# A change to a kernel

A Trainium2 kernel in Tile. Each change is traced through the code before it is run; then its result is given, and at the end why.

## The inputs

From the reference program:

~~~python
kernel_name = 'mk_conv_preact_d2_conv_nchw768_32eb48'
~~~

The reference program's inputs, by name, type and shape:

~~~text
x: float32 [2, 768, 64, 64]
L0_conv_in_proj_w: float32 [1536, 768]
L0_conv_conv_w: float32 [1536, 1, 3, 3]
L0_conv_conv_b: float32 [1536]
L0_conv_x_proj_w: float32 [56, 1536]
L0_conv_dt_w: float32 [1, 1536, 48]
L0_conv_dt_b: float32 [1, 1536]
L0_conv_A_log: float32 [1, 1536, 4]
L0_conv_D_param: float32 [1, 1536]
L0_conv_ln_g: float32 [1536]
L0_conv_ln_b: float32 [1536]
L0_conv_out_proj_w: float32 [768, 1536]
L1_conv_W_qkv: float32 [768, 768]
L1_conv_W_out: float32 [768, 768]
L1_conv_temp: float32 [12, 1]
~~~

## The kernel

This version passes the check below. Lines that stand in the diff are not repeated here, as marked.

~~~python
from contextlib import ExitStack
import concourse.bass as bass
import concourse.tile as tile
from concourse import mybir
from concourse._compat import with_exitstack
F32 = mybir.dt.float32
AF = mybir.ActivationFunctionType
ALU = mybir.AluOpType
AX = mybir.AxisListType
PSUM = bass.MemoryType.PSUM
DRAM = bass.MemoryType.DRAM
P = 128
NB, DM, H, W = 2, 768, 64, 64
L = H * W
DI = 2 * DM
R = DM // 16
NS = 4
RX = R + 2 * NS
KM = DM // P
KI = DI // P
G = 32
GC = DM // G
HEADS = 12
HD = DM // HEADS
EPS = 1e-5
TR = 8
TL = TR * W
NT = H // TR
NI = NB * NT
NQ0 = NI * KI
QL = 512
NQ = L // QL
NBLK = L // P
PC_W, PC_A, PC_D, PC_CB, PC_DB, PC_G, PC_B, PC_N = 0, 9, 13, 14, 15, 16, 17, 18
# ... lines 35 to 42 stand in the diff
XM = XD2 + R
def group_norm_stats(nc, pool, ps_tile, mv, gavg, gsel, mean, rstd):
    def group_average(src, dst):
        pg = ps_tile("pg")
        for k in range(KM):
            nc.tensor.matmul(pg[:G, 0:1], gavg[:, k, :], src[:, k : k + 1], start=(k == 0), stop=(k == KM - 1))
        gs = pool.tile([G, 1], F32, tag="gn_g", name="gs")
        nc.vector.tensor_copy(gs, pg[:G, 0:1])
        pb = ps_tile("pb")
        for k in range(KM):
            nc.tensor.matmul(pb[:, k : k + 1], gsel[:, k, :], gs, start=True, stop=True)
        nc.vector.tensor_copy(dst, pb[:, :KM])
    cm = pool.tile([P, KM], F32, tag="gn_cm", name="cm")
    nc.vector.tensor_copy(cm, mv[:, :, 0])
    group_average(cm, mean)
    d = pool.tile([P, KM], F32, tag="gn_d", name="d")
    nc.vector.tensor_sub(d, cm, mean)
    nc.vector.tensor_mul(d, d, d)
    nc.vector.tensor_add(d, d, mv[:, :, 1])
    var = pool.tile([P, KM], F32, tag="gn_var", name="var")
    group_average(d, var)
    nc.vector.tensor_scalar_add(var, var, EPS)
    sd = pool.tile([P, KM], F32, tag="gn_sd", name="sd")
# ... lines 66 to 78 stand in the diff
    bias_o = wp.tile([P, KM], F32, name="bias_o")
    xscale = [wp.tile([P, KM], F32, name=f"xscale{b}") for b in range(NB)]
    xbias = [wp.tile([P, KM], F32, name=f"xbias{b}") for b in range(NB)]
    xv = [x[b].rearrange("(k p) h w -> p k (h w)", p=P) for b in range(NB)]
# ... lines 83 to 146 stand in the diff
    psC = ctx.enter_context(tc.tile_pool(name="l0_psc", bufs=1, space=PSUM))
    psZ = ctx.enter_context(tc.tile_pool(name="l0_psz", bufs=1, space=PSUM))
# ... lines 149 to 179 stand in the diff
        wis[n] = w
    def load_wo(g):
        r = g % KI
# ... lines 183 to 225 stand in the diff
        for q, j in enumerate(PE_TAPS):
            nc.scalar.activation(dg[:, q, :], ident, AF.Copy, scale=pc[:, c, PC_W + j : PC_W + j + 1])
        dgs[a] = dg
    def taps_pe(a):
        xs, dg = xs_bufs[a % 2], dgs.pop(a)
        acc = psC.tile([P, 512], F32, tag="acc", name=f"acc{a}")
        for q, j in enumerate(PE_TAPS):
            dy, dx = divmod(j, 3)
            nc.tensor.matmul(
                acc, dg[:, q, :], xs[:, dy : dy + TR, dx : dx + W], start=(q == 0), stop=(q == len(PE_TAPS) - 1)
            )
        accs[a] = acc
    def taps_dve(a):
        c = a % KI
        xs, acc = xs_bufs[a % 2], accs.pop(a).rearrange("p (h w) -> p h w", w=W)
        u = slots.tile([P, TL], F32, tag="u", name=f"u{a}")
        us[a] = u
        for j in DVE_TAPS:
            dy, dx = divmod(j, 3)
            dst = u.rearrange("p (h w) -> p h w", w=W) if j == DVE_TAPS[-1] else acc
            nc.vector.scalar_tensor_tensor(
                dst, xs[:, dy : dy + TR, dx : dx + W], pc[:, c, PC_W + j : PC_W + j + 1], acc, ALU.mult, ALU.add
            )
    def silu(a):
        nc.scalar.activation(us[a], us[a], AF.Silu, bias=pc[:, a % KI, PC_CB : PC_CB + 1])
    def x_proj(a):
        i, c, b, t = where(a)
        if c == 0:
            pxs[i] = psX.tile([P, 512], F32, tag="px", name=f"px{i}")
        nc.tensor.matmul(pxs[i][:XM, :], xp_w[:, c, :], us[a], start=(c == 0), stop=(c == KI - 1))
    def x_dbl(i):
        nc.scalar.copy(xd, pxs.pop(i)[:XM, :])
        nc.sync.dma_start(bc_dr[i], xd[R : R + 2 * NS, :])
    def load_bc(i, h):
        nc.sync.dma_start(bc[:, h * NS : (h + 1) * NS, :], bc_dr[i][h * NS : (h + 1) * NS, :].partition_broadcast(P))
    def dt_pair(g):
        pz = psZ.tile([P, 2, 512], F32, tag="pz", name=f"pz{g}")
        for e in range(2):
            r = slice(e * XD2, e * XD2 + R)
            nc.tensor.matmul(pz[:, e, :], dt_w[r, (g % KI) // 2, :], xd[r, :], start=True, stop=True)
        pzs[g] = pz
    def softplus_pair(g):
        pz = pzs.pop(g)
        for e in range(2):
            deltas[g + e] = wk.tile([P, TL], F32, tag="delta", name=f"dl{g + e}", bufs=3)
            nc.scalar.activation(deltas[g + e], pz[:, e, :], AF.Softplus, bias=pc[:, (g + e) % KI, PC_DB : PC_DB + 1])
    def exps(g):
        c = g % KI
        for n in range(NS):
            nc.scalar.activation(das[g % 2][:, n, 1:], deltas[g], AF.Exp, scale=neg_a[:, c, n : n + 1])
    def du(g):
        dus[g] = wk.tile([P, TL], F32, tag="du", name=f"du{g}")
        nc.gpsimd.tensor_mul(dus[g], deltas.pop(g), us[g])
    def sum1(g):
        da = das[g % 2]
        nc.gpsimd.tensor_add(da[:, 0:2, 1:], da[:, 0:2, 1:], da[:, 2:4, 1:])
    def sum2(g):
        da = das[g % 2]
# ... lines 284 to 296 stand in the diff
        i, c, b, t = where(g)
        if t < NT - 1:
            nc.scalar.copy(state[c], s[:, :, TL])
    def tail(g):
        nc.vector.scalar_tensor_tensor(
            us[g], us[g], pc[:, g % KI, PC_D : PC_D + 1], das[g % 2][:, 0, 1:], ALU.mult, ALU.add
        )
    def square(g):
        sqs[g] = wk.tile([P, TL], F32, tag="sq", name=f"sq{g}", bufs=3)
        nc.scalar.activation(sqs[g], us[g], AF.Square)
    def sums_pair(g):
        i, c, b, t = where(g)
        if c == 0:
            sts[i] = psS.tile([P, 512], F32, tag="st", name=f"st{i}")
        st = sts[i]
        for j in range(4):
            e = j % 2
            src = us[g + e] if j < 2 else sqs.pop(g + e)
            nc.tensor.matmul(st[32 * j : 32 * (j + 1), :], ones[:, :32], src, start=(c == 0), stop=(c == KI - 2))
    def norm_sums(i):
        pt = wk.tile([P, TL], F32, tag="sq", name=f"pt{i}", bufs=3)
        nc.scalar.copy(pt, sts.pop(i))
        sqs["pt"] = pt
    def norm_rs(i):
        pt = sqs.pop("pt")
        pm = psZ.tile([P, 2, 512], F32, tag="pz", name=f"pm{i}")
        for e in range(2):
            nc.tensor.matmul(pm[:, e, :], comb[:, e, :], pt, start=True, stop=True)
        mu2 = wk.tile([P, TL], F32, tag="sq", name=f"mu2_{i}", bufs=3)
        nc.scalar.activation(mu2, pm[:, 0, :], AF.Square)
        return pm, mu2
    def norm_rs2(i, pm, mu2):
        nc.vector.scalar_tensor_tensor(mu2, mu2, -1.0, pm[:, 1, :], ALU.mult, ALU.add)
        nc.vector.tensor_scalar_max(mu2, mu2, 0.0)
        nc.scalar.activation(rs, mu2, AF.Ln, bias=eps_c)
        nc.scalar.activation(rs, rs, AF.Exp, scale=-0.5)
    def load_xr(g):
        i, r = (g - BEHIND) // KI, g % KI
        b, t = divmod(i, NT)
        for e in range(2):
            m = 2 * (r // 4) + e
            xr = wk.tile([P, TL], F32, tag="xr", name=f"xr{i}_{m}", bufs=3)
            nc.sync.dma_start(xr, xv[b][:, m, t * TL : (t + 1) * TL])
            xrs[i, m] = xr
    def out_proj(g):
        i, r = (g - BEHIND) // KI, g % KI
        w = wos.pop(g)
        if r % 4 == 0:
            pos[0] = psO.tile([P, 2, 512], F32, tag="po", name=f"po{g}")
        po = pos[0]
        for kk in range(3):
            k = 3 * (r % 4) + kk
            for e in range(2):
                nc.tensor.matmul(
                    po[:, e, :], w[:, kk, e * P : (e + 1) * P], us[i * KI + k], start=(k == 0), stop=(k == KI - 1)
                )
            if r // 4 == 2:
                del us[i * KI + k]
    def out_evict(g):
        po = pos[0]
        for e in range(2):
            o = wk.tile([P, TL], F32, tag="o", name=f"o{g}_{e}")
            nc.vector.tensor_mul(o, po[:, e, :], rs)
            os_[e] = o
    def out_store(g):
        i, r = (g - 1 - BEHIND) // KI, (g - 1) % KI
        b, t = divmod(i, NT)
        for e in range(2):
            m = 2 * (r // 4) + e
            xr = xrs.pop((i, m))
# ... lines 367 to 396 stand in the diff
            if BEHIND <= g + 1 < NQ0 + BEHIND:
# ... lines 398 to 442 stand in the diff
            rs_now = g % KI == 2 and BEHIND < g < NQ0 + BEHIND
            if rs_now:
                pm, mu2 = norm_rs(g // KI - 1)
            if 0 <= g - 1 < NQ0:
                sum1(g - 1)
            if do_b:
                du(g)
            if 0 <= g - 1 < NQ0:
                sum2(g - 1)
            if do_b:
                scan(g)
                if g % KI == KI - 1 and g + 1 < NQ0:
                    load_bc(g // KI + 1, 0)
            if rs_now:
# ... lines 457 to 480 stand in the diff
                x_dbl(g // KI + 1)
            if g % 2 == 0 and 0 <= g - 2 < NQ0:
# ... lines 483 to 491 stand in the diff
    wk = ctx.enter_context(tc.tile_pool(name="l1wk", bufs=2))
    psO = ctx.enter_context(tc.tile_pool(name="l1_pso", bufs=2, space=PSUM))
    psQ = ctx.enter_context(tc.tile_pool(name="l1_psq", bufs=2, space=PSUM))
    psT = ctx.enter_context(tc.tile_pool(name="l1_pst", bufs=2, space=PSUM))
    psB = ctx.enter_context(tc.tile_pool(name="l1_psb", bufs=2, space=PSUM))
    w_qkv = wp.tile([P, KM, DM], F32, name="w_qkv")
    nc.scalar.dma_start(w_qkv, qkvT.rearrange("(k p) m -> p k m", p=P))
    temp = wp.tile([P, KM], F32, name="temp")
    nc.scalar.dma_start(temp, temp_c)
    hmask = wp.tile([P, 2], F32, name="hmask")
# ... lines 502 to 507 stand in the diff
            nc.vector.bn_aggr(mv[:, k, :], stats1[b][:, k, :, :])
        mean = wk.tile([P, KM], F32, tag="mean", name=f"mean1_{b}")
        rstd = wk.tile([P, KM], F32, tag="rstd", name=f"rstd1_{b}")
        group_norm_stats(nc, wk, lambda name: psO.tile([P, 512], F32, tag="pso", name=name), mv, gavg, gsel, mean, rstd)
        ss = wk.tile([P, KM, NQ], F32, tag="ss", name=f"ss{b}")
        return dict(mean=mean, rstd=rstd, ss=ss, w=[[None] * NQ for _ in range(KM)])
    def load_x(b, j):
        xt = xin.tile([P, KM, QL], F32, tag="xt", name=f"x1t{b}_{j}")
        nc.sync.dma_start(xt, x1[b].rearrange("(k p) l -> p k l", p=P)[:, :, j * QL : (j + 1) * QL])
        return xt
    def pass1(b, s, j):
        xt = load_x(b, j)
        for k in range(KM):
            nc.vector.tensor_scalar(
                xt[:, k, :], xt[:, k, :], s["mean"][:, k : k + 1], s["rstd"][:, k : k + 1], ALU.subtract, ALU.mult
            )
        for m in range(KM):
            pq = psQ.tile([P, QL], F32, tag="psq", name=f"pq{b}_{j}_{m}")
            for k in range(KM):
                nc.tensor.matmul(pq, w_qkv[:, k, m * P : (m + 1) * P], xt[:, k, :], start=(k == 0), stop=(k == KM - 1))
            w = slots.tile([P, QL], F32, tag="w", name=f"w{b}_{j}_{m}")
            nc.vector.tensor_copy(w, pq)
            junk = wk.tile([P, QL], F32, tag="sq", name=f"jk{b}_{j}_{m}")
            nc.scalar.activation(junk, w, AF.Square, accum_out=s["ss"][:, m, j : j + 1])
            s["w"][m][j] = w
    def softmax(b, s):
        nrm = wk.tile([P, KM], F32, tag="nrm", name=f"nrm{b}")
        nc.vector.tensor_reduce(nrm, s["ss"], AX.X, ALU.add)
        nc.scalar.activation(nrm, nrm, AF.Sqrt)
        nc.vector.tensor_scalar_max(nrm, nrm, 1e-12)
        nc.vector.reciprocal(nrm, nrm)
        nc.vector.tensor_mul(nrm, nrm, nrm)
        nc.vector.tensor_mul(nrm, nrm, temp)
        gcol = wk.tile([P, KM, 2], F32, tag="gcol", name=f"gcol{b}")
        for e in range(2):
            nc.vector.tensor_scalar_mul(gcol[:, :, e], nrm, hmask[:, e : e + 1])
        pi = wk.tile([P, NBLK, HEADS], F32, tag="pi", name=f"pi{b}", bufs=1)
        nb = QL // P
        for j in range(NQ):
            pl = psT.tile([P, 512], F32, tag="pst", name=f"pl{b}_{j}")
            plv = pl[:, : nb * HEADS].rearrange("p (q h) -> p q h", h=HEADS)
            for m in range(KM):
                w2 = wk.tile([P, QL], F32, tag="sq", name=f"w2{b}_{j}_{m}")
                nc.scalar.activation(w2, s["w"][m][j], AF.Square)
                for q in range(nb):
                    nc.tensor.matmul(
                        plv[:, q, 2 * m : 2 * m + 2], w2[:, q * P : (q + 1) * P], gcol[:, m, :], start=True, stop=True
                    )
            nc.vector.tensor_copy(pi[:, j * nb : (j + 1) * nb, :], plv)
        mx = wk.tile([P, NBLK], F32, tag="mx", name=f"mx{b}")
        bshape = [P, NBLK, HEADS]
        nc.vector.tensor_reduce(mx, pi, AX.X, ALU.max)
        nc.vector.tensor_sub(pi, pi, mx.unsqueeze(2).to_broadcast(bshape))
        nc.scalar.activation(pi, pi, AF.Exp)
        sm = wk.tile([P, NBLK], F32, tag="sm", name=f"sm{b}")
        nc.vector.tensor_reduce(sm, pi, AX.X, ALU.add)
        nc.vector.reciprocal(sm, sm)
        nc.vector.tensor_mul(pi, pi, sm.unsqueeze(2).to_broadcast(bshape))
        ph = wk.tile([P, HEADS], F32, tag="ph", name=f"ph{b}")
        nc.vector.tensor_reduce(ph, pi.rearrange("p q h -> p h q"), AX.X, ALU.add)
        pp = psT.tile([P, 512], F32, tag="pst", name=f"pp{b}")
        nc.tensor.matmul(pp[:, :HEADS], ones, ph, start=True, stop=True)
        ppv = pp[:, :HEADS].rearrange("p (m e) -> p m e", e=2)
        rp = wk.tile([P, KM], F32, tag="rp", name=f"rp{b}")
        for e in range(2):
            h = slice(e * HD, (e + 1) * HD)
            nc.vector.tensor_scalar_add(rp[h, :], ppv[h, :, e], 1e-8)
        nc.vector.reciprocal(rp, rp)
        s["pi"], s["rp"] = pi, rp
        s["dots"] = wk.tile([P, KM, NQ], F32, tag="dots", name=f"dots{b}")
    def pass2(b, s, j):
        nb = QL // P
        pt = psT.tile([P, 512], F32, tag="pst", name=f"pt{b}_{j}")
        for q in range(nb):
            nc.tensor.matmul(pt[:HEADS, q * P : (q + 1) * P], s["pi"][:, j * nb + q, :], ident, start=True, stop=True)
        pit = wk.tile([HEADS, QL], F32, tag="pit", name=f"pit{b}_{j}")
        nc.scalar.copy(pit, pt[:HEADS, :])
        for m in range(KM):
            pb = psB.tile([P, QL], F32, tag="psb", name=f"ppb{b}_{j}_{m}")
            nc.tensor.matmul(pb, esel[:, m, :], pit, start=True, stop=True)
            w = s["w"][m][j]
            v = slots.tile([P, QL], F32, tag="w", name=f"v{b}_{j}_{m}")
            nc.vector.tensor_mul(v, pb, w)
            junk = wk.tile([P, QL], F32, tag="jk2", name=f"jk2{b}_{j}_{m}")
            nc.vector.tensor_tensor_reduce(
                junk, v, w, 1.0, 0.0, ALU.mult, ALU.add, s["dots"][:, m, j : j + 1]
            )
            s["w"][m][j] = v
    def attn(b, s):
        wo = wp.tile([P, KM, DM], F32, tag="w_out", name=f"w_out{b}")
        nc.scalar.dma_start(wo, woutT.rearrange("(k p) m -> p k m", p=P))
        at = wk.tile([P, KM], F32, tag="at", name=f"at{b}")
        nc.vector.tensor_reduce(at, s["dots"], AX.X, ALU.add)
        nc.vector.tensor_mul(at, at, s["rp"])
        nc.vector.tensor_scalar_add(at, at, 1.0)
        nc.vector.reciprocal(at, at)
        nc.vector.tensor_scalar_mul(at, at, -1.0)
        for k in range(KM):
            nc.vector.tensor_scalar_mul(wo[:, k, :], wo[:, k, :], at[:, k : k + 1])
        s["wo"] = wo
    def pass3(b, s, j):
        for m in range(KM):
            xr = wk.tile([P, QL], F32, tag="xr", name=f"xr1_{b}_{j}_{m}", bufs=3)
            nc.sync.dma_start(xr, x1[b][m * P : (m + 1) * P, j * QL : (j + 1) * QL])
            po = psO.tile([P, QL], F32, tag="pso", name=f"po1_{b}_{j}_{m}")
            for k in range(KM):
                nc.tensor.matmul(po, s["wo"][:, k, m * P : (m + 1) * P], s["w"][k][j], start=(k == 0), stop=(k == KM - 1))
            nc.vector.tensor_add(xr, po, xr)
            nc.sync.dma_start(out[b][m * P : (m + 1) * P, j * QL : (j + 1) * QL], xr)
        for m in range(KM):
            s["w"][m][j] = None
    prev = None
    for b in range(NB):
        s = pass1_setup(b)
        for j in range(NQ):
            if prev is not None:
                pass3(b - 1, prev, j)
            pass1(b, s, j)
        softmax(b, s)
        for j in range(NQ):
            pass2(b, s, j)
        attn(b, s)
        prev = s
    for j in range(NQ):
# ... lines 632 to 638 stand in the diff
    dram = ctx.enter_context(tc.tile_pool(name="dram", bufs=1, space=DRAM))
    x1 = [dram.tile([DM, L], F32, name=f"x1_{b}") for b in range(NB)]
    stats1 = [keep.tile([P, KM, NT, 6], F32, name=f"stats1_{b}") for b in range(NB)]
    ident = keep.tile([P, P], F32, name="ident")
# ... lines 643 to 661 stand in the diff
    from concourse.bass_utils import run_bass_kernel_spmd
    a = {k: np.asarray(v) for k, v in inputs.items()}
    def rows(v, n):
        return v.reshape(KI, P, n).transpose(1, 0, 2)
    p0 = "L0_conv_"
    pc = np.concatenate(
        [
            rows(a[p0 + "conv_w"], 9),
            rows(a[p0 + "A_log"], NS),
            rows(a[p0 + "D_param"], 1),
            rows(a[p0 + "conv_b"], 1),
            rows(a[p0 + "dt_b"], 1),
            rows(a[p0 + "ln_g"], 1),
            rows(a[p0 + "ln_b"], 1),
        ],
        axis=2,
    )
    temp_c = np.repeat(a["L1_conv_temp"].reshape(KM, 2), HD, axis=1).T
    ch = np.arange(DM)
    gavg = np.zeros((DM, G), np.float32)
    gavg[ch, ch // GC] = 1.0 / GC
    gsel = np.zeros((G, DM), np.float32)
    gsel[ch // GC, ch] = 1.0
# ... lines 685 to 690 stand in the diff
    esel[ch // HD, ch] = 1.0
    in_wP = a[p0 + "in_proj_w"].T.reshape(KM, P, KI, P).transpose(2, 1, 0, 3)
    xpT = a[p0 + "x_proj_w"].T.reshape(KI, P, RX)
    xp_wP = np.zeros((P, KI, XM), np.float32)
    xp_wP[:, :, :RX] = xpT.transpose(1, 0, 2)
    xp_wP[:, :, XD2:] = xpT[:, :, :R].transpose(1, 0, 2)
    dtT = a[p0 + "dt_w"][0].T.reshape(R, KI // 2, 2, P)
    dt_wP = np.zeros((XM, KI // 2, P), np.float32)
    dt_wP[:R] = dtT[:, :, 0]
    dt_wP[XD2:] = dtT[:, :, 1]
    arrays = {
        "x": a["x"],
        "in_wP": in_wP,
        "xp_wP": xp_wP,
        "dt_wP": dt_wP,
# ... lines 706 to 716 stand in the diff
    }
    arrays = {k: np.ascontiguousarray(v) for k, v in arrays.items()}
    nc = bacc.Bacc("TRN2", target_bir_lowering=False, num_devices=1)
    args = {
        k: nc.dram_tensor(k, v.shape, mybir.dt.from_np(v.dtype), kind="ExternalInput").ap() for k, v in arrays.items()
    }
    out = nc.dram_tensor("out", (NB, DM, H, W), F32, kind="ExternalOutput").ap()
    with tile.TileContext(nc) as tc:
        mamba_then_attention(tc, out=out, **args)
    r = run_bass_kernel_spmd(nc, [arrays], core_ids=[0])
    return r.results[0]["out"]
~~~

## The check

Each version is built for the chip and then run in the instruction-level simulator with its race detector on. The run must end, and the outputs must be finite and agree with the reference within bounds. A version can fail by a data race, a semaphore race, a deadlock, NaN or inf, wrong values, a read of memory that it has not written, or a refusal by the build. The simulator fills memory that was never written with NaN and refuses most reads of bytes that still belong to an earlier tile. Tile gives a tile its slot at its first write; tiles of one tag take their slots in the order in which the code first writes them, while other ready work may be reordered; a deadlock over slots is found when the kernel is built.

## Change 1, to the kernel above

~~~diff
--- before.py
+++ after.py
@@ -35,8 +35,8 @@
 EXPLN_SET = "natural_log_exp_and_others"
 SILU_SET = "silu_and_others"
 SOFTPLUS_SET = "softplus"
-PE_TAPS = (4, 1)
-DVE_TAPS = (0, 2, 3, 5, 6, 7, 8)
+PE_TAPS = (1, 4, 7)
+DVE_TAPS = (0, 2, 3, 5, 6, 8)
 AHEAD = 15
 BEHIND = 12
 XD2 = 64
@@ -66,13 +66,15 @@
     nc.scalar.activation(sd, var, AF.Sqrt)
     nc.vector.reciprocal(rstd, sd)
 @with_exitstack
-def layer0(ctx, tc, nc, consts, x, in_wP, xp_wP, dt_wP, out_wT, pc_in, comb_in, wo_dr, bc_dr, x1, stats1):
-    ident, ones, gavg, gsel, one_c, eps_c = consts
+def layer0(ctx, tc, nc, consts, x, in_wP, xp_wP, dt_wP, out_wT, pc_in, comb_in, pick_in, gavg_in, gsel_in, wo_dr, bc_dr, x1, stats1):
+    ident, ones, eps_c = consts
     wp = ctx.enter_context(tc.tile_pool(name="l0w", bufs=1))
     pc = wp.tile([P, KI, PC_N], F32, name="pc")
     nc.sync.dma_start(pc, pc_in)
     comb = wp.tile([P, 2, P], F32, name="comb")
     nc.sync.dma_start(comb, comb_in)
+    pick = wp.tile([2, P + 1], F32, name="pick")
+    nc.sync.dma_start(pick, pick_in)
     xp_w = wp.tile([P, KI, XM], F32, name="xp_w")
     dt_w = wp.tile([XM, KI // 2, P], F32, name="dt_w")
     neg_a = wp.tile([P, KI, NS], F32, name="neg_a")
@@ -83,64 +85,19 @@
     gp = ctx.enter_context(tc.tile_pool(name="l0gn", bufs=1))
     st_in = [gp.tile([P, KM, L // 512, 6], F32, name="st_in")] * NB
     mv_in = [gp.tile([P, KM, 2], F32, name=f"mv_in{b}") for b in range(NB)]
-    def gn_finish(b, ps_tile):
-        for k in range(KM):
-            nc.vector.bn_aggr(mv_in[b][:, k, :], st_in[b][:, k, :, :])
-        mean = gp.tile([P, KM], F32, name=f"xmean{b}")
-        group_norm_stats(nc, gp, ps_tile, mv_in[b], gavg, gsel, mean, xscale[b])
-        nc.vector.tensor_mul(xbias[b], mean, xscale[b])
-        nc.vector.tensor_scalar_mul(xbias[b], xbias[b], -1.0)
-    with tc.tile_pool(name="l0st", bufs=1) as sp, tc.tile_pool(name="l0st_ps", bufs=1, space=PSUM) as pp:
-        HL = L // 2
-        wg = sp.tile([P, KI, DM], F32, name="wg")
-        for k in range(0, KI, 3):
-            nc.scalar.dma_start(wg[:, k : k + 3, :], out_wT[k * P : (k + 3) * P, :].rearrange("(k p) m -> p k m", p=P))
-        nc.scalar.dma_start(xp_w, xp_wP)
-        nc.scalar.dma_start(dt_w, dt_wP)
-        nc.scalar.activation(neg_a, pc[:, :, PC_A : PC_A + NS], AF.Exp)
-        nc.vector.tensor_scalar_mul(neg_a, neg_a, -1.0)
-        pb = pp.tile([P, 512], F32, tag="b", name="pbo")
-        for m in range(KM):
-            for k in range(KI):
-                nc.tensor.matmul(
-                    pb[:, m : m + 1], wg[:, k, m * P : (m + 1) * P], pc[:, k, PC_B : PC_B + 1], start=(k == 0), stop=(k == KI - 1)
-                )
-        wm = pp.tile([P, 2, 512], F32, tag="m", name="pwm")
-        for k in range(KI):
-            nc.gpsimd.tensor_scalar_mul(wg[:, k, :], wg[:, k, :], pc[:, k, PC_G : PC_G + 1])
-        HM = DM // 2
-        for k in range(KI):
-            for e in range(2):
-                nc.tensor.matmul(wm[:, e, :HM], ones, wg[:, k, e * HM : (e + 1) * HM], start=(k == 0), stop=(k == KI - 1))
-        wmean = sp.tile([P, 2, HM], F32, name="wmean")
-        nc.scalar.mul(wmean, wm[:, :, :HM], 1.0 / DI)
-        for k in range(KI):
-            nc.gpsimd.tensor_sub(wg[:, k, :], wg[:, k, :], wmean.rearrange("p e m -> p (e m)"))
-            nc.scalar.dma_start(
-                wo_dr[:, k // 3, :, k % 3, :].rearrange("q p m -> p q m"), wg[:, k, :].rearrange("p (q m) -> p q m", m=2 * P)
-            )
-        for k in range(KM):
-            for h in range(2):
-                xt = sp.tile([P, HL], F32, tag="xt", name=f"xg{k}_{h}", bufs=6)
-                nc.sync.dma_start(xt, xv[0][:, k, h * HL : (h + 1) * HL])
-                for s in range(HL // 512):
-                    nc.vector.bn_stats(st_in[0][:, k, h * (HL // 512) + s, :], xt[:, s * 512 : (s + 1) * 512])
-        nc.vector.tensor_copy(bias_o, pb[:, :KM])
-        gn_finish(0, lambda name: pp.tile([P, 512], F32, tag="g", name=name, bufs=2))
     xs_bufs = [wp.tile([P, TR + 2, W + 2], F32, name=f"xs{j}") for j in range(2)]
+    carry = [wp.tile([P, 2, W], F32, name=f"carry{c}") for c in range(KI)]
+    state = [wp.tile([P, NS], F32, name=f"state{c}") for c in range(KI)]
+    zst = wp.tile([P, NS], F32, name="zst")
+    nc.gpsimd.memset(zst, 0.0)
     for xs in xs_bufs:
         nc.gpsimd.memset(xs, 0.0)
-    carry = [wp.tile([P, 2, W], F32, name=f"carry{c}") for c in range(KI)]
-    state = [wp.tile([P, NS], F32, name=f"state{c}") for c in range(KI)]
-    bc = wp.tile([P, 2 * NS, TL], F32, name="bc")
-    das = [wp.tile([P, NS, TL + 1], F32, name=f"da{j}") for j in range(2)]
-    for da in das:
-        nc.gpsimd.memset(da[:, :, 0], 0.0)
-    s = wp.tile([P, NS, TL + 1], F32, name="s")
+    for c in range(KI):
+        nc.gpsimd.memset(carry[c][:, 0, :], 0.0)
     xd = wp.tile([XM, TL], F32, name="xd")
     rs = wp.tile([P, TL], F32, name="rs")
     xin = ctx.enter_context(tc.tile_pool(name="l0x", bufs=9))
-    slots = ctx.enter_context(tc.tile_pool(name="l0u", bufs=AHEAD + BEHIND + 8))
+    slots = ctx.enter_context(tc.tile_pool(name="l0u", bufs=AHEAD + BEHIND + 9))
     wst = ctx.enter_context(tc.tile_pool(name="l0s", bufs=5))
     wk = ctx.enter_context(tc.tile_pool(name="l0wk", bufs=2))
     psA = ctx.enter_context(tc.tile_pool(name="l0_psa", bufs=1, space=PSUM))
@@ -149,31 +106,84 @@
     psX = ctx.enter_context(tc.tile_pool(name="l0_psx", bufs=1, space=PSUM))
     psO = ctx.enter_context(tc.tile_pool(name="l0_pso", bufs=1, space=PSUM))
     psS = ctx.enter_context(tc.tile_pool(name="l0_pss", bufs=1, space=PSUM))
+    pieces = {}
+    def gn_load(b, v):
+        k, h = divmod(v, L // 512)
+        if b == 0:
+            pieces[b, v] = slots.tile([P, 512], F32, tag="u", name=f"xg{b}_{v}")
+        else:
+            tag, bufs = (("delta", 3), ("sq", 3), ("o", 2))[v % 8 // 3]
+            pieces[b, v] = wk.tile([P, 512], F32, tag=tag, name=f"xg{b}_{v}", bufs=bufs)
+        nc.sync.dma_start(pieces[b, v], xv[b][:, k, h * 512 : (h + 1) * 512])
+    def gn_piece(b, v):
+        k, h = divmod(v, L // 512)
+        nc.vector.bn_stats(st_in[b][:, k, h, :], pieces.pop((b, v)))
+    def gn_finish(b):
+        for k in range(KM):
+            nc.vector.bn_aggr(mv_in[b][:, k, :], st_in[b][:, k, :, :])
+        gavg = wst.tile([P, KM, G], F32, tag="w", name=f"gavg{b}")
+        nc.sync.dma_start(gavg, gavg_in)
+        gsel = wst.tile([G, KM, P], F32, tag="w", name=f"gsel{b}")
+        nc.sync.dma_start(gsel, gsel_in)
+        mean = gp.tile([P, KM], F32, name=f"xmean{b}")
+        group_norm_stats(
+            nc, gp, lambda name: psZ.tile([P, 512], F32, tag="pz", name=f"{name}{b}"), mv_in[b], gavg, gsel, mean, xscale[b]
+        )
+        nc.vector.tensor_mul(xbias[b], mean, xscale[b])
+        nc.vector.tensor_scalar_mul(xbias[b], xbias[b], -1.0)
+    HM = DM // 2
+    def out_weights_load(sp):
+        wg = sp.tile([P, KI, DM], F32, name="wg")
+        for k in range(0, KI, 3):
+            nc.sync.dma_start(wg[:, k : k + 3, :], out_wT[k * P : (k + 3) * P, :].rearrange("(k p) m -> p k m", p=P))
+        return wg
+    def out_weights(sp, wg):
+        gb = psO.tile([P, 2, 512], F32, tag="po", name="pgb")
+        for e in range(2):
+            for k in range(KI):
+                nc.tensor.matmul(
+                    gb[:2, e, :HM], pc[:, k, PC_G : PC_B + 1], wg[:, k, e * HM : (e + 1) * HM], start=(k == 0), stop=(k == KI - 1)
+                )
+        rows = sp.tile([2, 2, HM], F32, name="gb_rows")
+        nc.scalar.copy(rows, gb[:2, :, :HM])
+        rv = rows.rearrange("r e m -> r (e m)")
+        pb = psS.tile([P, 512], F32, tag="st", name="pbo")
+        for m in range(KM):
+            nc.tensor.matmul(pb[:, m : m + 1], rv[:, m * P : (m + 1) * P], pick[:, P : P + 1], start=True, stop=True)
+        nc.scalar.copy(bias_o, pb[:, :KM])
+        wm = psO.tile([P, 2, 512], F32, tag="po", name="pwm")
+        for e in range(2):
+            nc.tensor.matmul(wm[:, e, :HM], pick[:, :P], rows[:, e, :], start=True, stop=True)
+        wmean = sp.tile([P, 2, HM], F32, name="wmean")
+        nc.scalar.copy(wmean, wm[:, :, :HM])
+        for k in range(KI):
+            nc.gpsimd.tensor_scalar_mul(wg[:, k, :], wg[:, k, :], pc[:, k, PC_G : PC_G + 1])
+            nc.gpsimd.tensor_sub(wg[:, k, :], wg[:, k, :], wmean.rearrange("p e m -> p (e m)"))
+    def out_weights_store(wg, k):
+        nc.sync.dma_start(
+            wo_dr[:, k // 3, :, k % 3, :].rearrange("q p m -> p q m"), wg[:, k, :].rearrange("p (q m) -> p q m", m=2 * P)
+        )
     us, deltas, dus, sqs = {}, {}, {}, {}
     xts, x0s, wis, wos, pas, accs, dgs, pxs, pzs, sts, pos, xrs, os_ = {}, {}, {}, {}, {}, {}, {}, {}, {}, {}, {}, {}, {}
     def where(n):
         i, c = divmod(n, KI)
         return i, c, i // NT, i % NT
-    def x_rows(t):
-        return TR * t + 1, min(TR * (t + 1) + 1, H)
     def load_x(i, k):
         b, t = divmod(i, NT)
-        r0, r1 = x_rows(t)
-        n = (r1 - r0) * W
         xt = xin.tile([P, TL], F32, tag="xt", name=f"xt{i}_{k}")
-        nc.sync.dma_start(xt[:, :n], xv[b][:, k, r0 * W : r1 * W])
+        n = min(TL, L - W - t * TL)
+        nc.sync.dma_start(xt[:, :n], xv[b][:, k, W + t * TL : W + t * TL + n])
+        if n < TL and b + 1 < NB:
+            nc.sync.dma_start(xt[:, n:], xv[b + 1][:, k, : TL - n])
         xts[i, k] = xt
-        if t == 0 and k == 0:
-            x0s[i] = wk.tile([P, KM, W], F32, tag="x0", name=f"x0_{i}", bufs=1)
-            nc.sync.dma_start(x0s[i], xv[b][:, :, :W])
     def norm_x(i, k):
         b, t = divmod(i, NT)
-        r0, r1 = x_rows(t)
-        n = (r1 - r0) * W
-        sc, bi = xscale[b][:, k : k + 1], xbias[b][:, k : k + 1]
-        nc.scalar.activation(xts[i, k][:, :n], xts[i, k][:, :n], AF.Identity, bias=bi, scale=sc)
-        if t == 0:
-            nc.scalar.activation(x0s[i][:, k, :], x0s[i][:, k, :], AF.Identity, bias=bi, scale=sc)
+        n = min(TL, L - W - t * TL)
+        for bb, c in ((b, slice(0, n)), (b + 1, slice(n, TL))):
+            if bb < NB and c.start < TL:
+                nc.scalar.activation(
+                    xts[i, k][:, c], xts[i, k][:, c], AF.Identity, bias=xbias[bb][:, k : k + 1], scale=xscale[bb][:, k : k + 1]
+                )
     def load_wi(n):
         w = wst.tile([P, KM, P], F32, tag="w", name=f"wi{n}")
         nc.sync.dma_start(w, in_wP[n % KI])
@@ -183,43 +193,40 @@
         w = wst.tile([P, 3, 2 * P], F32, tag="w", name=f"wo{g}")
         nc.sync.dma_start(w, wo_dr[r // 4, r % 4])
         wos[g] = w
+    def row0(n):
+        if n == 0:
+            x0s[0] = wk.tile([P, KM, W], F32, tag="xr", name="x0", bufs=3)
+            nc.sync.dma_start(x0s[0], xv[0][:, :, :W])
+            for k in range(KM):
+                nc.scalar.activation(
+                    x0s[0][:, k, :], x0s[0][:, k, :], AF.Identity, bias=xbias[0][:, k : k + 1], scale=xscale[0][:, k : k + 1]
+                )
+        p0 = psZ.tile([P, 512], F32, tag="pz", name=f"pa0_{n}")
+        for k in range(KM):
+            nc.tensor.matmul(p0[:, :W], wis[n][:, k, :], x0s[0][:, k, :], start=(k == 0), stop=(k == KM - 1))
+        nc.scalar.copy(carry[n][:, 1, :], p0[:, :W])
     def in_proj(n):
         i, c, b, t = where(n)
-        r0, r1 = x_rows(t)
+        nn = TL if t < NT - 1 or b + 1 < NB else TL - W
         w = wis.pop(n)
-        xs = xs_bufs[n % 2]
-        if t == 0:
-            p0 = psA.tile([P, 512], F32, tag="psa", name=f"pa0_{n}")
-            for k in range(KM):
-                nc.tensor.matmul(p0[:, :W], w[:, k, :], x0s[i][:, k, :], start=(k == 0), stop=(k == KM - 1))
-            pas[n, 0] = p0
-        pas[n, 1] = (w, xs)
-    def in_proj_evict0(n):
-        i, c, b, t = where(n)
-        w, xs = pas[n, 1]
-        if t == 0:
-            nc.gpsimd.memset(xs[:, 0, :], 0.0)
-            nc.scalar.copy(xs[:, 1, 1 : W + 1], pas.pop((n, 0))[:, :W])
-        else:
-            nc.scalar.copy(xs[:, 0:2, 1 : W + 1], carry[c])
-    def in_proj_main(n):
-        i, c, b, t = where(n)
-        r0, r1 = x_rows(t)
-        nn = (r1 - r0) * W
-        w, xs = pas.pop((n, 1))
         pa = psA.tile([P, 512], F32, tag="psa", name=f"pa{n}")
         for k in range(KM):
             nc.tensor.matmul(pa[:, :nn], w[:, k, :], xts[i, k][:, :nn], start=(k == 0), stop=(k == KM - 1))
-        pas[n] = (pa, xs)
+        pas[n] = pa
     def in_proj_evict(n):
         i, c, b, t = where(n)
-        r0, r1 = x_rows(t)
-        pa, xs = pas.pop(n)
-        nc.scalar.copy(xs[:, 2 : 2 + r1 - r0, 1 : W + 1], pa[:, : (r1 - r0) * W].rearrange("p (h w) -> p h w", w=W))
-        if t == NT - 1:
+        pa = pas.pop(n)
+        xs = xs_bufs[n % 2]
+        nr = TR if t < NT - 1 else TR - 1
+        nc.scalar.copy(xs[:, 0:2, 1 : W + 1], carry[c])
+        nc.scalar.copy(xs[:, 2 : 2 + nr, 1 : W + 1], pa[:, : nr * W].rearrange("p (h w) -> p h w", w=W))
+        if t < NT - 1:
+            nc.scalar.copy(carry[c], pa[:, (TR - 2) * W :].rearrange("p (h w) -> p h w", w=W))
+        else:
             nc.gpsimd.memset(xs[:, TR + 1, :], 0.0)
-        else:
-            nc.scalar.copy(carry[c], pa[:, (TR - 2) * W :].rearrange("p (h w) -> p h w", w=W))
+            if b + 1 < NB:
+                nc.gpsimd.memset(carry[c][:, 0, :], 0.0)
+                nc.scalar.copy(carry[c][:, 1, :], pa[:, (TR - 1) * W :])
     def diag(a):
         c = a % KI
         dg = wk.tile([P, len(PE_TAPS), P], F32, tag="dg", name=f"dg{a}")
@@ -284,13 +291,12 @@
         nc.gpsimd.tensor_add(da[:, 0, 1:], da[:, 0, 1:], da[:, 1, 1:])
     def scan(g):
         i, c, b, t = where(g)
-        if t:
-            nc.vector.tensor_copy(s[:, :, 0], state[c])
-        else:
-            nc.vector.memset(s[:, :, 0], 0.0)
         nc.vector.tensor_mul(s[:, :, 1:], dus.pop(g).unsqueeze(1).to_broadcast([P, NS, TL]), bc[:, :NS, :])
         sf = s.rearrange("p n l -> p (n l)")
         nc.vector.tensor_tensor_scan(sf, das[g % 2].rearrange("p n l -> p (n l)"), sf, 0.0, ALU.mult, ALU.add)
+    def state_in(g):
+        i, c, b, t = where(g)
+        nc.scalar.copy(s[:, :, 0], state[c] if t else zst)
     def times_c(g):
         nc.vector.tensor_mul(das[g % 2][:, :, 1:], s[:, :, 1:], bc[:, NS:, :])
     def state_out(g):
@@ -367,30 +373,25 @@
             nc.vector.scalar_tensor_tensor(xr, os_[e], bias_o[:, m : m + 1], xr, ALU.add, ALU.add)
             nc.vector.bn_stats(stats1[b][:, m, t, :], xr)
             nc.sync.dma_start(x1[b][m * P : (m + 1) * P, t * TL : (t + 1) * TL], xr)
-    stage = [bc[:, :NS, :], bc[:, NS:, :], das[0][:, :, 1:], das[1][:, :, 1:], s[:, :, 1:]]
-    n_stage = 2 * KM
-    def stage_load(v):
-        k, h = divmod(v, 2)
-        nc.sync.dma_start(
-            stage[v % len(stage)], xv[1][:, k, h * (L // 2) : (h + 1) * (L // 2)].rearrange("p (n l) -> p n l", l=512)
-        )
-    def stage_stats(v):
-        k, h = divmod(v, 2)
-        for n in range(NS):
-            nc.vector.bn_stats(st_in[1][:, k, h * NS + n, :], stage[v % len(stage)][:, n, :])
-    C0 = KI * ((AHEAD + 2 + KI - 1) // KI)
+    N_PIECE = KM * (L // 512)
+    PER_STEP = 3
     with tc.manual_schedule():
-        g0 = -AHEAD - 2
+        for v in range(N_PIECE):
+            gn_load(0, v)
+            gn_piece(0, v)
         for k in range(KM):
             load_x(0, k)
         load_wi(0)
+        nc.sync.dma_start(xp_w, xp_wP)
+        nc.sync.dma_start(dt_w, dt_wP)
+        gn_finish(0)
         for k in range(KM):
             norm_x(0, k)
-        xq = [(i, k) for i in range(1, NI) for k in range(KM)]
-        xn = list(xq)
-        loaded = set()
-        for g in range(g0, NQ0 + BEHIND + 1):
+        nc.scalar.activation(neg_a, pc[:, :, PC_A : PC_A + NS], AF.Exp)
+        nc.scalar.mul(neg_a, neg_a, -1.0)
+        def step(g, prep=None):
             a, n = g + AHEAD, g + AHEAD + 2
+            v = n
             do_b, do_c = 0 <= g < NQ0, BEHIND <= g < NQ0 + BEHIND
             if n + 1 < NQ0:
                 load_wi(n + 1)
@@ -398,45 +399,43 @@
                 load_wo(g + 1)
             if do_c and g % 4 == 1:
                 load_xr(g)
-            v = g - g0
-            if v < n_stage:
-                stage_load(v)
+            if n < KI:
+                row0(n)
+            for q in range(v * PER_STEP, min((v + 1) * PER_STEP, N_PIECE)):
+                gn_load(1, q)
+            if g % 2 == 1 and 0 <= g + 1 < NQ0:
+                dt_pair(g + 1)
             if n < NQ0:
                 in_proj(n)
-            if do_c and False:
-                pass
             if BEHIND < g and (g - BEHIND) % 4 == 0:
                 out_evict(g)
             if 0 <= a < NQ0:
                 taps_dve(a)
-            if 0 <= v - 2 < n_stage:
-                stage_stats(v - 2)
-            if v - 2 == n_stage:
-                gn_finish(1, lambda name: psZ.tile([P, 512], F32, tag="pz", name=name))
-            if n < NQ0:
-                in_proj_evict0(n)
-                in_proj_main(n)
-            if g % 2 == 1 and 0 <= g + 1 < NQ0:
-                dt_pair(g + 1)
-            if g % 4 == 1 and 0 < a <= NQ0:
+            for q in range((v - 1) * PER_STEP, min(v * PER_STEP, N_PIECE)):
+                if q >= 0:
+                    gn_piece(1, q)
+            if v * PER_STEP == N_PIECE:
+                gn_finish(1)
+            if 0 <= a + 1 < NQ0:
+                diag(a + 1)
+            do_silu = g % 4 == 1 and 0 < a <= NQ0
+            do_soft = g % 2 == 1 and 0 <= g + 1 < NQ0
+            if do_silu:
                 nc.scalar.preload_act_table_set(SILU_SET)
                 for q in range(4):
                     silu(a - 4 + q)
-            if g % 2 == 1 and 0 <= g + 1 < NQ0:
+            if do_soft:
                 nc.scalar.preload_act_table_set(SOFTPLUS_SET)
                 softplus_pair(g + 1)
-            if g % 2 == 1 and (0 <= g + 1 < NQ0 or (g % 4 == 1 and 0 < a <= NQ0)):
+            if do_soft or do_silu:
                 nc.scalar.preload_act_table_set(EXPLN_SET)
             if n < NQ0:
                 in_proj_evict(n)
-            if 0 <= n < NQ0:
                 i, c, b, t = where(n)
                 if i + 1 < NI:
-                    nl = {6: [0], 7: [1], 8: [2], 11: [3, 4, 5]}.get(c, [])
-                    for k in nl:
+                    for k in {6: [0], 7: [1], 8: [2], 11: [3, 4, 5]}.get(c, []):
                         load_x(i + 1, k)
-                    nn = {8: [0], 9: [1], 10: [2], 11: [3, 4, 5]}.get(c, [])
-                    for k in nn:
+                    for k in {8: [0], 9: [1], 10: [2], 11: [3, 4, 5]}.get(c, []):
                         norm_x(i + 1, k)
             if g % KI == 1 and BEHIND < g < NQ0 + BEHIND:
                 norm_sums(g // KI - 1)
@@ -457,24 +456,28 @@
                 norm_rs2(g // KI - 1, pm, mu2)
             if 0 <= g - 1 < NQ0:
                 tail(g - 1)
+            if g == -1:
+                load_bc(0, 0)
+                load_bc(0, 1)
             if 0 <= g + 1 < NQ0:
-                if g == -1:
-                    load_bc(0, 0)
-                    load_bc(0, 1)
                 exps(g + 1)
             if do_b:
                 state_out(g)
+            if 0 <= g - 1 < NQ0:
+                square(g - 1)
+            if do_b:
                 times_c(g)
                 if g % KI == KI - 1 and g + 1 < NQ0:
                     load_bc(g // KI + 1, 1)
-            if 0 <= g - 1 < NQ0:
-                square(g - 1)
+            if 0 <= g + 1 < NQ0:
+                state_in(g + 1)
+            if 0 <= a + 1 < NQ0:
+                taps_pe(a + 1)
             if do_c:
                 out_proj(g)
-            if 0 <= a + 1 < NQ0:
-                diag(a + 1)
-                taps_pe(a + 1)
-            if g % 4 == 1 and 0 < a <= NQ0:
+            if prep:
+                prep()
+            if do_silu:
                 for q in range(4):
                     x_proj(a - 4 + q)
             if g % KI == KI - 2 and 0 <= g // KI + 1 < NI:
@@ -483,9 +486,25 @@
                 sums_pair(g - 2)
             if BEHIND < g and (g - BEHIND) % 4 == 0:
                 out_store(g)
+        with tc.tile_pool(name="l0st", bufs=1) as sp:
+            wg = out_weights_load(sp)
+            for g in range(-AHEAD - 2, -1):
+                step(g, (lambda: out_weights(sp, wg)) if g == -AHEAD + 5 else None)
+                if g >= -AHEAD + 7:
+                    for k in ((g + AHEAD - 7) * 2, (g + AHEAD - 7) * 2 + 1):
+                        if k < KI:
+                            out_weights_store(wg, k)
+        late = ctx.enter_context(tc.tile_pool(name="l0l", bufs=1))
+        bc = late.tile([P, 2 * NS, TL], F32, name="bc")
+        das = [late.tile([P, NS, TL + 1], F32, name=f"da{j}") for j in range(2)]
+        for da in das:
+            nc.gpsimd.memset(da[:, :, 0], 0.0)
+        s = late.tile([P, NS, TL + 1], F32, name="s")
+        for g in range(-1, NQ0 + BEHIND + 1):
+            step(g)
 @with_exitstack
-def layer1(ctx, tc, nc, consts, x1, stats1, qkvT, woutT, temp_c, hmask_in, esel_in, out):
-    ident, ones, gavg, gsel, one_c, eps_c = consts
+def layer1(ctx, tc, nc, consts, x1, stats1, qkvT, woutT, temp_c, gavg_in, gsel_in, hmask_in, esel_in, out):
+    ident, ones, eps_c = consts
     wp = ctx.enter_context(tc.tile_pool(name="l1w", bufs=1))
     slots = ctx.enter_context(tc.tile_pool(name="l1s", bufs=KM * NQ + 4))
     xin = ctx.enter_context(tc.tile_pool(name="l1x", bufs=2))
@@ -502,6 +521,10 @@
     nc.scalar.dma_start(hmask, hmask_in)
     esel = wp.tile([HEADS, KM, P], F32, name="esel")
     nc.scalar.dma_start(esel, esel_in)
+    gavg = wp.tile([P, KM, G], F32, name="gavg")
+    nc.scalar.dma_start(gavg, gavg_in)
+    gsel = wp.tile([G, KM, P], F32, name="gsel")
+    nc.scalar.dma_start(gsel, gsel_in)
     def pass1_setup(b):
         mv = wk.tile([P, KM, 2], F32, tag="mv", name=f"mv1_{b}")
         for k in range(KM):
@@ -632,7 +655,7 @@
         pass3(NB - 1, prev, j)
 @with_exitstack
 def mamba_then_attention(
-    ctx, tc, x, in_wP, xp_wP, dt_wP, out_wT, pc_in, comb_in, qkvT, woutT, temp_c, ident_in, gavg_in, gsel_in, hmask_in, esel_in, out
+    ctx, tc, x, in_wP, xp_wP, dt_wP, out_wT, pc_in, comb_in, pick_in, qkvT, woutT, temp_c, ident_in, gavg_in, gsel_in, hmask_in, esel_in, out
 ):
     nc = tc.nc
     keep = ctx.enter_context(tc.tile_pool(name="keep", bufs=1))
@@ -643,19 +666,13 @@
     nc.sync.dma_start(ident, ident_in)
     ones = keep.tile([P, P], F32, name="ones")
     nc.vector.memset(ones, 1.0)
-    gavg = keep.tile([P, KM, G], F32, name="gavg")
-    nc.sync.dma_start(gavg, gavg_in.rearrange("(k p) g -> p k g", p=P))
-    gsel = keep.tile([G, KM, P], F32, name="gsel")
-    nc.sync.dma_start(gsel, gsel_in)
-    one_c = keep.tile([P, 1], F32, name="one_c")
-    nc.vector.memset(one_c, 1.0)
     eps_c = keep.tile([P, 1], F32, name="eps_c")
     nc.vector.memset(eps_c, EPS)
-    consts = (ident, ones, gavg, gsel, one_c, eps_c)
+    consts = (ident, ones, eps_c)
     wo_dr = dram.tile([KM // 2, KI // 3, P, 3, 2 * P], F32, name="wo_dr")
     bc_dr = [dram.tile([2 * NS, TL], F32, name=f"bc_dr{i}") for i in range(NI)]
-    layer0(tc, nc, consts, x, in_wP, xp_wP, dt_wP, out_wT, pc_in, comb_in, wo_dr, bc_dr, x1, stats1)
-    layer1(tc, nc, consts, x1, stats1, qkvT, woutT, temp_c, hmask_in, esel_in, [out[b].rearrange("c h w -> c (h w)") for b in range(NB)])
+    layer0(tc, nc, consts, x, in_wP, xp_wP, dt_wP, out_wT, pc_in, comb_in, pick_in, gavg_in, gsel_in, wo_dr, bc_dr, x1, stats1)
+    layer1(tc, nc, consts, x1, stats1, qkvT, woutT, temp_c, gavg_in, gsel_in, hmask_in, esel_in, [out[b].rearrange("c h w -> c (h w)") for b in range(NB)])
 def kernel(**inputs):
     import numpy as np
     import concourse.bacc as bacc
@@ -685,6 +702,9 @@
     comb = np.zeros((P, 2, P), np.float32)
     comb[[0, 32], 0, :] = 1.0 / DI
     comb[[64, 96], 1, :] = 1.0 / DI
+    pick = np.zeros((2, P + 1), np.float32)
+    pick[0, :P] = 1.0 / DI
+    pick[1, P] = 1.0
     hmask = np.zeros((P, 2), np.float32)
     hmask[np.arange(P), np.arange(P) // HD] = 1.0
     esel = np.zeros((HEADS, DM), np.float32)
@@ -706,11 +726,12 @@
         "out_wT": a[p0 + "out_proj_w"].T,
         "pc_in": pc,
         "comb_in": comb,
+        "pick_in": pick,
         "qkvT": a["L1_conv_W_qkv"].T,
         "woutT": a["L1_conv_W_out"].T,
         "temp_c": temp_c,
         "ident_in": np.eye(P, dtype=np.float32),
-        "gavg_in": gavg,
+        "gavg_in": gavg.reshape(KM, P, G).transpose(1, 0, 2),
         "gsel_in": gsel.reshape(G, KM, P),
         "hmask_in": hmask,
         "esel_in": esel.reshape(HEADS, KM, P),
~~~

### Trace

1. Hunks, in order.
- Taps: `PE_TAPS` has 3 entries, so `dg` is [128,3,128]; `DVE_TAPS` has 6.
- `layer0` head: `pick` [2,129] is added and `consts` shrinks.
- The old prologue pools go. `carry[:,0]` and the new `zst` are memset. Tag `u` gets 36 slots.
- New `gn_load`, `gn_piece`, `gn_finish` (tags `u`, `delta`, `sq`, `o`, `w`, `pz`) and `out_weights*` (tags `po`, `st`, pool `l0st`). `load_x` and `norm_x` append row 0 of the next batch.
- `row0` (tags `xr`, `pz`) writes `carry[n][:,1]`; `in_proj` is one group in `psa`.
- `state_in` on ScalarE replaces the VectorE seed of `s[:,:,0]`.
- The prologue moves inside `manual_schedule`; the loop body becomes `step`.
- `dt_pair` and `diag` move earlier. `gn_finish(1)` runs at `v * PER_STEP == N_PIECE`.
- `state_in`, `square`, `taps_pe` and `prep` are placed in the tail.
- Pool `l0st` covers g = -17..-2; pool `l0l` (`bc`, `das`, `s`) follows it.
- `layer1` loads its own `gavg` and `gsel`; the host adds `pick` and reshapes `gavg`.

2. Does SBUF fit while `l0st` is open? Bytes per partition:
- `l0w`: 864+1024+516+5376+3072+192+120+5280+6144+192+16+2048+2048 = 26892.
- `l0gn`: about 1400. `l0x`: 18432. `l0u`: 36×2048 = 73728. `l0s`: 5×3072 = 15360.
- `l0wk`: dg 3072, delta 6144, du 4096, sq 6144, xr 6144, o 4096 = 29696.
- `keep`: 3332. `l0st`: 36864+3072+3072 = 43008.

The sum is 211848. Rounding the small tiles up to 32 bytes adds roughly 500. The Trainium skill, "SBUF — State Buffer", gives about 208 KiB usable per partition, which is 212992 bytes. It fits by some 600 bytes, against a limit that is only approximate. `l0l` needs 16384+16416+8208 = 41008, less than `l0st`. PSUM tags are unchanged: psa 1, acc 1, pz 2, px 1, po 2, st 1 make 8 banks.

3. Are rows and carries right? `n = min(512, 4032 - 512t)` is 512 for t = 0..6 and 448 for t = 7.
- i = 0: rows 1..8 are projected. `carry[c][:,0]` is memset to zero, and `row0(n)` writes `carry[n][:,1]` before `in_proj_evict(n)` copies it.
- t = 3: `carry[c]` takes `pa[:, 384:]`, the last two projected rows.
- i = 7: columns 448..511 hold row 0 of batch 1, normalised with `xscale[1]`, and land in `carry[c][:,1]` beside a fresh zero row.
- i = 15: `nn = TL - W` and `nr = 7` keep every read inside the 448 written columns.

`xscale[1]` is first read by `norm_x` while i = 6, long after g = -1. The taps 1,4,7 and 0,2,3,5,6,8 cover all nine, and tap 8 still writes `u`.

4. Is `out_weights` the same arithmetic? `pc[:, k, 16:18]` as stationary gives row 0 = Σ g·W and row 1 = Σ b·W, one group per bank. `pick[:, 128]` = (0,1) selects row 1 into `pb[:, m]`, six single matmuls with `start=True`. `pick[:, :128]` spreads row 0 / DI over the partitions. `gb` is released by `nc.scalar.copy(rows, ...)` before `wm` takes `po`. GpSimd touches only `wg`, `pc` and `wmean`, all in SBUF. Stores run at g = -8..-3 for k = 0..11, and `load_wo(12)` is first issued at g = 11.

5. Do the statistics pieces starve their tags? Step v loads q = 3v..3v+2 and then consumes 3v-3..3v-1. The tags form a ring of 8 slots (3 delta, 3 sq, 2 o), so q reuses the slot of q-8. At v = 2, q = 8 needs the slot of q = 0, consumed at v = 1. At v = 15, q = 47 needs that of q = 39, consumed at v = 14. Pieces 45..47 are consumed at v = 16, ahead of `square(0)` at g = 1. In tag `w`, `wi0`, `gavg0` and `gsel0` take three of five slots; at g = -1 two `wi` tiles and two more take four. No tag runs dry.

6. Is `s[:,:,0]` written before each scan? `state_in(0)` runs at g = -1 from `zst`, after `s` is created. In step g the order is `scan(g)`, `state_out(g)`, `times_c(g)`, `state_in(g+1)`. `state[c]` for g+1 was written 12 steps earlier, and t = 0 picks `zst`. The zero in `da[:,:,0]` restarts the recurrence at the seed, so the values match.

7. Who holds the single `pz` slot (`bufs=1`) at each step? For g = -17..-6, `row0` allocates it and evicts it at once. `norm_rs` takes it at even g, and `dt_pair` at odd g. The remaining user is `gn_finish(1)`: `v * 3 == 48` gives v = n = 16, so g = -1. In the old loop it fell at v = 14, g = -3, where `dt_pair` did not run. At g = -1, `g % 2 == 1 and 0 <= g + 1 < NQ0` is true. The code order in that step is:
- `dt_pair(0)` writes `pz0` into the slot.
- `gn_finish(1)`: the matmul into `pg` needs that slot; `pb`, the second `pg` and `pb`, `var`, and `nc.scalar.activation(sd, var, AF.Sqrt)` all follow from it.
- `diag(15)` and `silu` are next on ScalarE where their conditions hold (`-1 % 4 == 3`, so only `diag`).
- `softplus_pair(0)` holds the only reads of `pz0`, both on ScalarE.

The slot is freed only when both Softplus instructions finish. They stand behind the Sqrt in ScalarE's stream, and the Sqrt needs `pg`, which needs the slot. The Trainium skill, "PSUM — Partial Sum Buffer", states that the ScalarE queue is strict FIFO. The block sits under `tc.manual_schedule()`, with table preloads placed by hand between the activations; its definition is not among the printed lines. In the written order the cycle Sqrt → `pg` → slot → Softplus → Sqrt is closed, and only a scheduler that lifts Softplus over the Sqrt would break it.

8. Remaining moves. `dt_pair(g+1)` at g = 11 reads `xd` written by `x_dbl` at g = 10, and at g = 9 it reads the earlier `xd` before that overwrite. `diag(a+1)` uses one of two `dg` slots. `taps_pe(a+1)` follows `taps_dve(a)`, which frees `acc`. `x0` leaves tag `xr` after n = 11, before `load_xr` at g = 13. `gavg_in` now has shape [128,6,32], equal to both tiles that load it.

9. Weighing. The values, shapes and first writes trace clean. Two risks remain. The space total is within about 600 bytes of an approximate limit, so a refusal is possible but not indicated by the sum. The `pz` cycle at g = -1 follows on every run that keeps the written order, and the new position of `dt_pair` above `gn_finish(1)` creates it. It ranks first, and it should be reported as a slot deadlock when the kernel is built. The expected result is a deadlock.

Verdict before the run: it deadlocks (chance of passing: 20 in 100).

### Result

The version deadlocked.

~~~text
DeadlockException: Deadlock detected!
Tile pg1_1247 (needed by I-1248, InstMatmult from kernel.py::48) is waiting for a slot of tag 'pz' of pool 'l0_psz' (bufs=1); all of that tag's slots are held by pz0_1214.
Tile wi20_1418 (needed by I-1419, InstDMACopy from kernel.py::189) is waiting for a slot of tag 'w' of pool 'l0s' (bufs=5); all of that tag's slots are held by gavg1_1240, gsel1_1242, wi17_1212, wi18_1316, wi19_1354.
If the tiles on a line above must be live at the same time, raise bufs= for their tag or give some of them another tag.
  line 745, in kernel: with tile.TileContext(nc) as tc:
~~~

## Trying a fix

Step 7 found this fault at g = -1: `pg1_1247` waits for the one `pz` slot, held by `pz0_1214` from `dt_pair(0)`. The `wi20_1418` line follows from it, since `gavg1_1240` and `gsel1_1242` stay unread. The repair tried moves `gn_finish(1)`, with its last pieces, before `dt_pair(0)`.

~~~diff
--- before.py
+++ after.py
@@ -404,4 +404,9 @@
             for q in range(v * PER_STEP, min((v + 1) * PER_STEP, N_PIECE)):
                 gn_load(1, q)
+            for q in range((v - 1) * PER_STEP, min(v * PER_STEP, N_PIECE)):
+                if q >= 0:
+                    gn_piece(1, q)
+            if v * PER_STEP == N_PIECE:
+                gn_finish(1)
             if g % 2 == 1 and 0 <= g + 1 < NQ0:
                 dt_pair(g + 1)
@@ -412,9 +417,4 @@
             if 0 <= a < NQ0:
                 taps_dve(a)
-            for q in range((v - 1) * PER_STEP, min(v * PER_STEP, N_PIECE)):
-                if q >= 0:
-                    gn_piece(1, q)
-            if v * PER_STEP == N_PIECE:
-                gn_finish(1)
             if 0 <= a + 1 < NQ0:
                 diag(a + 1)
~~~

The four PSUM tiles of `gn_finish(1)` now pass through the `pz` slot before `pz0` takes it, and VectorE evicts each one. Tag `w` then holds `wi16`, `wi17`, `gavg1` and `gsel1`, four of five slots. Each piece is still read after its load and before its ring slot is reused. No space is added. The remaining risks are a wait in a left-out line, or wrong values that the deadlock hid; neither shows in the trace. Chance of passing: 86 in 100.

The patched version passed the check.

The run confirms that the build orders every instruction, the race detector stays quiet and the outputs agree; the patched version was not run on a chip. The patch cures the fault. At g = -1, `dt_pair(0)` and `in_proj(16)` now stand behind the statistics, and in earlier steps the `gn_piece` reads precede `taps_dve`.

## Why change 1 failed

With `bufs=1`, the readers of a tile must be able to finish before the tag's next tile is written. The rule comes from the message and from the code, where the holder's only reads are written after the new tile and share ScalarE with its `AF.Sqrt`. Before the change, `gn_finish(1)` ran at g = -3, where `dt_pair` does not run, and its line also stood above `dt_pair` in the loop.

On a chip. The build stops while the instructions are being ordered, so no program exists and nothing reaches a chip.

The trace in hindsight. Step 7 decided it and holds; it rested on the unprinted `tc.manual_schedule()` keeping the written order, which the deadlock supports. Step 5's "No tag runs dry" is false of the failing version: the message shows all five `w` slots held, a consequence of the `pz` cycle. Step 2's sums recount to 26892, 29696, 43008 and 211848, and its figures for `l0gn` and `keep` to about 1400 and to 3332. The patched version, with its pool lines unchanged, settles the space doubt, since it builds.

To carry over. When a call is moved or retriggered inside a hand-ordered loop and it allocates from a `bufs=1` tag, compute the trip on which it fires and check that every reader of the slot's current holder can finish without waiting, through its data or its engine's order, for anything that needs the new tile. Writing those readers before the call ensures this, provided that neither they nor the work they wait for needs a slot that is freed only behind the new tile.
